# A change to a kernel

A Trainium2 kernel in raw Bass. Each change is traced through the code before it is run; then its result is given, and at the end why.

## The inputs

From the reference program:

~~~python
kernel_name = 'mk_seq_preln_d2_jaxref_r4_4d40c8'
~~~

The reference program's inputs, by name, type and shape:

~~~text
L0_attn_x: float32 [8, 512, 256]
L0_attn_wq: float32 [256, 256]
L0_attn_bq: float32 [256]
L0_attn_wk: float32 [256, 256]
L0_attn_bk: float32 [256]
L0_attn_wv: float32 [256, 256]
L0_attn_bv: float32 [256]
L0_attn_wo: float32 [256, 256]
L0_attn_bo: float32 [256]
L0_attn_cos: float32 [800, 16]
L0_attn_sin: float32 [800, 16]
L0_ffn_router_weight: float32 [256, 8]
L0_ffn_w1: float32 [8, 256, 704]
L0_ffn_w2: float32 [8, 352, 256]
L1_attn_ln_g: float32 [256]
L1_attn_ln_b: float32 [256]
L1_attn_W_in: float32 [1024, 256]
L1_attn_conv_w: float32 [512, 1, 4]
L1_attn_conv_b: float32 [512]
L1_attn_W_x: float32 [48, 512]
L1_attn_W_dt: float32 [512, 16]
L1_attn_b_dt: float32 [512]
L1_attn_A_log: float32 [512, 16]
L1_attn_Dp: float32 [512]
L1_attn_W_out: float32 [256, 512]
L1_ffn_gate_W: float32 [256, 8]
L1_ffn_gate_b: float32 [8]
L1_ffn_expert_W: float32 [8, 256, 256]
L1_ffn_expert_b: float32 [8, 256]
~~~

## The kernel

This version passes the check below. Parts that the changes do not touch are left out, as marked.

~~~python
from contextlib import ExitStack
import numpy as np
import concourse.bass as bass
from concourse import mybir
ALU = mybir.AluOpType
ACT = mybir.ActivationFunctionType
AX = mybir.AxisListType
F32 = mybir.dt.float32
F32R = mybir.dt.float32r
P = 128
D = 256
NB, T = 8, 512
NT = NB * T // P
NH = 16
DK = D // NH
NJ = D // DK
SCALE = DK ** -0.5
HEADS = (0, 2, 1, 3)
def wait(eng, sem, value):
    if not isinstance(value, int) or value > 0:
        eng.wait_ge(sem, value)
def attention_phase(nc, all_sems, A, x_out):
    with ExitStack() as ctx:
        sb = lambda name, shape, dt=F32: ctx.enter_context(nc.sbuf_tensor("at_" + name, shape, dt))
        sem = lambda name: all_sems("at_" + name)
        x_in = A["x"]
        ident = sb("ident", [P, P])
        cosb, sinb, signb = (sb(n, [P, D]) for n in ("cosb", "sinb", "signb"))
        cols = sb("cols", [P, 11])
        bqk = sb("bqk", [P, 4])
        wraw = sb("wraw", [P, 2, 2, D])
        wrot = sb("wrot", [P, 2, D])
        w_hi = sb("w_hi", [P, 2, 2, D], F32R)
        w_lo = sb("w_lo", [P, 2, 2, D], F32R)
# ... lines 35 to 38 left out
        eps = sb("eps", [P, 1])
        xin = sb("xin", [P, 4, D])
        stats = sb("stats", [P, 6])
# ... lines 42 to 53 stand in the diff
        mx = sb("mx", [P, 2, 16])
        nm = sb("nm", [4, 512])
        nm_parts = sb("nm_parts", [4, 2, 512], F32R)
        probs = sb("probs", [P, 4, 4, 512])
        oc = sb("oc", [P, 512])
        sums = sb("sums", [P, 512])
# ... lines 60 to 66 stand in the diff
        o_ps = ctx.enter_context(nc.psum_tensor("at_o_ps", [P, 512], F32))
        f_ps = ctx.enter_context(nc.psum_tensor("at_f_ps", [P, 512], F32))
        w_in, wprep, const_set = sem("w_in"), sem("wprep"), sem("const_set")
        x_loaded = [sem(f"x_loaded{r}") for r in range(4)]
        stats_done, aggr_done = sem("stats_done"), sem("aggr_done")
        ln_done, rsq_done = sem("ln_done"), sem("rsq_done")
        pool_chain = sem("pool_chain")
# ... lines 74 to 80 stand in the diff
        mT_ready, nm_made, nm_hi_ready, nm_ready, nm_stored, nm_rows = (sem(n) for n in ("mT_ready", "nm_made", "nm_hi_ready", "nm_ready", "nm_stored", "nm_rows"))
# ... lines 82 to 90 stand in the diff
                first = [(ident, A["ident"]), (cosb, A["cosb"]), (sinb, A["sinb"]), (signb, A["signb"]),
                         (cols, A["at_cols"]), (wv, A["wvT"].rearrange("(k c) e -> c k e", k=2)),
                         (bvt, A["bvt"]), (wo, A["wo_pad"]), (bo, A["bo_rep"])]
                for dst, src in first:
                    sp.dma_start(dst[tuple(slice(None) for _ in dst.shape)], src).then_inc(w_in, 16)
                for m in range(2):
                    if m:
                        sp.wait_ge(wprep, 5)
                    for v, n in enumerate((("wqT", "wqTs"), ("wkT", "wkTs"))[m]):
                        sp.dma_start(wraw[:, v, :, :], A[n].rearrange("(k c) e -> c k e", k=2)).then_inc(w_in, 16)
                def load_stack(u):
                    r, n = u % 4, u // 4
# ... lines 103 to 114 stand in the diff
                    wait(sp, nm_rows, 32 * (u - 3))
                    sp.dma_start(nscr[r].rearrange("s h (c n) -> c (s h) n", c=4),
                                 nm_parts[:, :, :].bitcast(F32).rearrange("c s (h n) -> c (s h) n", h=4)).then_inc(nm_stored, 16)
                    sp.wait_ge(nm_stored, 16 * (u + 1))
                    for half in range(2):
# ... lines 120 to 146 stand in the diff
                        n = t // 4
                        wait(sp, x_stored, 16 * (n - 1))
                        sp.dma_start(xo[:, n % 2, :, :], x_in[n * 4 * P:(n + 1) * 4 * P, :].rearrange("(k p) c -> p k c", p=P)).then_inc(xo_loaded, 16)
                sp.wait_ge(x_stored, 16 * NB)
            @block.gpsimd
            def _(pool):
                fills = [(eps[:, :], 1e-5), (vau[:, :, :, :, :], 1.0), (qst[:, :, :, :].bitcast(F32), 0.0)]
                fills += [(kst[a:a + 32, :, :, :].bitcast(F32), v) for a, v in ((0, 0.0), (32, 1.0), (64, 0.0), (96, 1.0))]
                for n, (dst, value) in enumerate(fills):
                    wait(pool, const_set, n)
                    pool.memset(dst, value).then_inc(const_set, 1)
                def chain(ins, count):
# ... lines 159 to 189 stand in the diff
                        chain(pool.tensor_tensor(a, y, y, ALU.mult), 5 * u + 1)
                        chain(pool.tensor_tensor(b, v, eps[:, :], ALU.add), 5 * u + 2)
                        chain(pool.tensor_tensor(a, a, b, ALU.mult), 5 * u + 3)
                        chain(pool.tensor_scalar(a, a, -0.5, 1.5, ALU.mult, ALU.add), 5 * u + 4)
                        chain(pool.tensor_tensor(y, y, a, ALU.mult), 5 * u + 5)
                    if t % 4 == 3 and tile(t) is not None:
                        n = t // 4
                        pool.wait_ge(xo_loaded, 16 * (n + 1))
                        bo_all = bo[:, :].unsqueeze(1).broadcast_to([P, 4, D])
                        pool.tensor_tensor(xo[:, n % 2, :, :], xo[:, n % 2, :, :], bo_all, ALU.add).then_inc(xo_biased, 1)
            @block.scalar
            def _(act):
# ... lines 202 to 208 left out
                for t in SLOTS:
                    for k in range(16):
                        if tile(t) is not None:
                            exp(t, k)
                        if k == 3 and (u := tile(t - 1)) is not None:
                            act.wait_ge(pv_done, 4 * u + 4)
                            wait(act, oT_ready, u)
                            act.activation(oc[:, :], o_ps[:, :], ACT.Copy).then_inc(oc_ready, 1)
                        if k == 5 and (u := tile(t + 1)) is not None:
                            act.wait_ge(mT_ready, u + 1)
                            wait(act, nm_ready, u)
                            act.activation(nm[:, :], f_ps[0:4, :], ACT.Copy, scale=-1.0).then_inc(nm_made, 1)
                        if k == 8 and (u := tile(t - 1)) is not None:
                            act.wait_ge(sums_ready, u + 1)
                            act.activation(rsum[:, 0, :], sums[:, :], ACT.Ln).then_inc(lsum_done, 1)
                        if k == 9 and (u := tile(t - 1)) is not None:
# ... lines 225 to 242 stand in the diff
                def link(ins):
                    done[0] += 1
                    ins.then_inc(wprep, 1)
                    dve.wait_ge(wprep, done[0])
                dve.wait_ge(w_in, 16 * 11)
                link(dve.tensor_tensor(sinb[:, :], sinb[:, :], signb[:, :], ALU.mult))
                for m in range(2):
                    if m:
                        dve.wait_ge(w_in, 16 * 13)
                    for kt in range(2):
                        link(dve.tensor_tensor(wraw[:, 1, kt, :], wraw[:, 1, kt, :], sinb[:, :], ALU.mult)) if kt == 0 else \
                            dve.tensor_tensor(wraw[:, 1, kt, :], wraw[:, 1, kt, :], sinb[:, :], ALU.mult).then_inc(wprep, 1)
                    done[0] += 1
                    cos2 = cosb[:, :].unsqueeze(1).broadcast_to([P, 2, D])
                    dve.wait_ge(wprep, done[0])
                    link(dve.tensor_tensor(wrot[:, :, :], wraw[:, 0, :, :], cos2, ALU.mult))
                    link(dve.tensor_tensor(wrot[:, :, :], wrot[:, :, :], wraw[:, 1, :, :], ALU.add))
                    link(dve.tensor_copy(w_hi[:, m, :, :], wrot[:, :, :]))
                    link(dve.tensor_tensor(w_lo[:, m, :, :], wrot[:, :, :], w_hi[:, m, :, :], ALU.subtract))
                link(dve.tensor_tensor(cols[:, 9:10], cols[:, 9:10], cols[:, 10:11], ALU.mult))
                link(dve.tensor_scalar(cols[:, 4:8], cols[:, 4:8], cols[:, 9:10], None, ALU.mult))
                link(dve.tensor_scalar(bqk[:, :], cols[:, 0:4], cols[:, 8:9], None, ALU.mult))
                link(dve.tensor_tensor(bqk[:, :], bqk[:, :], cols[:, 4:8], ALU.add))
# ... lines 266 to 275 left out
                for t in SLOTS:
                    ahead = tile(t + 2)
                    if (p := tile(t - 6)) is not None:
                        n, a = p // 4, p % 4
                        dve.wait_ge(xo_biased, n + 1)
# ... lines 281 to 293 stand in the diff
                    max_pair(ahead, 2)
                    if (u := tile(t - 1)) is not None:
# ... lines 296 to 311 stand in the diff
                        dve.wait_ge(v_ps_ready, u + 1)
                        wait(dve, pv_done, 4 * (u - 3))
# ... lines 314 to 319 stand in the diff
            def _(pe):
                pe.wait_ge(w_in, 16 * 13)
                pe.wait_ge(wprep, 17)
                pe.wait_ge(const_set, 7)
                def of_head(stack, r, h, rows, chunk=None):
                    half = slice(64 * (h // 2), 64 * (h // 2) + rows)
                    return stack[half, r, h % 2, :] if chunk is None else stack[half, r, h % 2, chunk * P:(chunk + 1) * P]
# ... lines 327 to 332 left out
                def scores(u, m):
                    if m == 0:
                        pe.wait_ge(stack_ready[u % 4], 192 * (u // 4 + 1))
# ... lines 336 to 340 left out
                def values(t, c):
                    pe.wait_ge(exp_done, 16 * t + 4 * c + 4)
                    if c == 0:
                        wait(pe, oc_ready, t)
                        pe.wait_ge(v_ready, t + 1)
# ... lines 346 to 348 left out
                def maxima_T(u):
                    pe.wait_ge(max_done, 8 * u + 8)
# ... lines 351 to 377 stand in the diff
                    pe.wait_ge(oT_ready, 4 * n + 4)
# ... lines 379 to 385 stand in the diff
                            scores_T(t, k)
                        if k % 2 and (u := tile(t + 2)) is not None:
                            scores(u, k // 2)
                        if k == 2 and (u := tile(t - 1)) is not None:
# ... lines 390 to 412 stand in the diff
    def begin(self, n):
        self.base, self.count = n * self.per_batch, 0
# ... lines 415 to 422 left out
def batch_slots(eng, slot):
    slot(-1, 1, (0, 0))
    slot(0, 0, (1, 1))
    with eng.Fori(0, (NB - 2) // 2) as i:
        slot(2 * i + 1, 1, (2 * i + 2, 0))
        slot(2 * i + 2, 0, (2 * i + 3, 1))
    slot(NB - 1, 1, None)
def dve_normalise(dve, steps, passed, x, xn, stats, mv, rs, eps, var_ready, rs_ready, xn_ready, n, part):
# ... lines 431 to 439 left out
    else:
# ... lines 441 to 443 left out
        steps(dve.tensor_scalar(b, v, eps, None, ALU.add))
        steps(dve.tensor_tensor(a, a, b, ALU.mult))
        steps(dve.tensor_scalar(a, a, -0.5, 1.5, ALU.mult, ALU.add))
        steps(dve.tensor_tensor(rs[:, 3, :], y, a, ALU.mult))
        for k in range(4):
            last = dve.tensor_scalar(xn[:, k, :], x[:, k, :], mv[:, k, 0:1], rs[:, 3, k:k + 1], ALU.subtract, ALU.mult)
        last.then_inc(xn_ready, 1)
def dve_top2(dve, steps, p, order, work, small, both=True):
    bc = lambda s: s.unsqueeze(2).broadcast_to([P, 4, 8])
    m, m1, c = work[:, 0], work[:, 1], work[:, 2]
    steps(dve.tensor_reduce(small[:, 0, :], p, AX.X, ALU.add))
# ... lines 455 to 457 left out
    for r, mask in enumerate((m, m1)):
# ... lines 459 to 463 left out
        if r == 0:
            left = work[:, 3]
            steps(dve.scalar_tensor_tensor(left, mask, -2.0, p, ALU.mult, ALU.add))
    if not both:
        return m, m1
    steps(dve.tensor_tensor(m, m, m1, ALU.add))
    return m
def moe_swiglu_phase(nc, sem, A, x_in, x_out):
    E, F = 8, 352
    FT = [(0, 128), (128, 128), (256, 96)]
    SLOTS = 2 * NT + E
    STRIDE = 6
    N_STEPS = 4 + 3 + 5 + 1 + 14 + 1
    with ExitStack() as ctx:
        sb = lambda name, shape, dt=F32: ctx.enter_context(nc.sbuf_tensor("m0_" + name, shape, dt))
        ident = sb("ident", [P, P])
# ... lines 480 to 484 left out
        steps_of = sb("steps_of", [P, NT])
        slot_no = sb("slot_no", [1, SLOTS])
        eps = sb("eps", [P, 1])
        x = sb("x", [P, 2, 4, D])
        xn = sb("xn", [P, 2, 4, D])
        stats, mv, rs = sb("stats", [P, 4, 6]), sb("mv", [P, 4, 2]), sb("rs", [P, 4, 4])
        xT = sb("xT", [P, 2, T])
        work, small = sb("work", [P, 4, 4, E]), sb("small", [P, 4, 4])
        route = sb("route", [P, 3, 4, E])
        both = sb("both", [P, 4, E])
        routes = sb("routes", [P, 5, NT, E])
        upto = sb("upto", [P, E, NT])
        cmp = sb("cmp", [P, E, NT])
        ends, starts, ntiles = (sb(q, [P, E]) for q in ("ends", "starts", "ntiles"))
        row = sb("row", [P, NT, E])
        scr2 = sb("scr2", [P, NT, E])
        pos_f, pos = sb("pos_f", [P, NT, 2]), sb("pos", [P, NT, 2], mybir.dt.int32)
        prob = sb("prob", [P, NT, 2])
        expert_f, expert = sb("expert_f", [1, SLOTS]), sb("expert", [1, SLOTS], mybir.dt.int32)
        lcmp = sb("lcmp", [1, SLOTS, E])
# ... lines 505 to 507 left out
        xs = xn
# ... lines 509 to 513 left out
        xs_d = nc.dram_tensor("m0_xs_list", (SLOTS * P, D), F32, kind="Internal").ap()
        o_d = nc.dram_tensor("m0_o_list", (SLOTS * P, D), F32, kind="Internal").ap()
        xn_d = nc.dram_tensor("m0_xn_rows", (NB * T, D), F32, kind="Internal").ap()
        y_ps = ctx.enter_context(nc.psum_tensor("m0_y_ps", [P, 2, 2, 512], F32))
        f_ps = ctx.enter_context(nc.psum_tensor("m0_f_ps", [P, 2, T], F32))
        o_ps = ctx.enter_context(nc.psum_tensor("m0_o_ps", [P, 512], F32))
        r_ps = ctx.enter_context(nc.psum_tensor("m0_r_ps", [P, 512], F32))
        names = """const_in w_hi w_ready steps var_ready ln_ready rs_ready xn_ready xn_stored xT_ps xT_ready logits z_ready
                   exp_ready both_ready ranks routed const_set zeroed gsteps expert_set idx_ready
                   xs_ps hi_ready lo_ready y_ready silu_ready g_ready gT_ps gT_hi_ready gT_lo_ready o_ready o_copied half x_done x_stored"""
        S = {q: sem("m0_" + q) for q in names.split()}
# ... lines 525 to 544 left out
        def batches(eng, slot):
            slot(0, 0)
            slot(1, 1)
            with eng.Fori(1, NB // 2) as i:
                slot(2 * i, 0)
                slot(2 * i + 1, 1)
        def ahead_batches(eng, slot):
            slot(0, 0)
            slot(1, 1)
            with eng.Fori(1, NB // 2 - 1) as i:
# ... lines 555 to 561 left out
        with nc.Block() as block:
            @block.sync
            def _(sp):
                sp.dma_start(x[:, 0, :, :], x_in[0:T, :].rearrange("(k p) c -> p k c", p=P)).then_inc(x_loaded[0], 16)
                for dst, src in ((ident[:, :], A["ident"]), (rw[:, :, :], A["m0_rw"]), (order[:, :, :], A["order"]), (tri[:, :, :], A["tri"]),
                                 (steps_of[:, :], A["steps_of"]), (slot_no[:, :], A["slot_no"])):
                    sp.dma_start(dst, src).then_inc(S["const_in"], 16)
                sp.dma_start(x[:, 1, :, :], x_in[T:2 * T, :].rearrange("(k p) c -> p k c", p=P)).then_inc(x_loaded[1], 16)
                def slot(n, b):
                    for j, (r, parts) in enumerate(pieces(n, b)):
                        wait(sp, S["w_ready"], 3 * n + j - 1)
                        for dst, src, _, _ in parts:
                            sp.dma_start(dst, src).then_inc(w_in[r], 16)
                    sp.wait_ge(S["xn_ready"], n + 1)
                    sp.dma_start(xn_d[bass.ds(n * T, T), :].rearrange("(k p) c -> p k c", p=P), xn[:, b, :, :]).then_inc(S["xn_stored"], 16)
# ... lines 577 to 586 left out
                sp.wait_ge(S["xn_stored"], 16 * NB)
                sp.wait_ge(S["zeroed"], 16 * (SLOTS // 4))
            @block.gpsimd
            def _(pool):
                pool.memset(eps[:, :], 1e-5).then_inc(S["const_set"], 1)
                pool.memset(rows_b[:, :, :], 0.0).then_inc(S["const_set"], 1)
                def slot(n, b):
                    for j, (r, parts) in enumerate(pieces(n, b)):
                        pool.wait_ge(S["w_hi"], 3 * n + j + 1)
# ... lines 596 to 600 left out
            def _(act):
                act.preload_act_table_set("natural_log_exp_and_others")
                act.wait_ge(S["const_set"], 1)
                def split(n, b, j):
                    r, parts = list(pieces(n, b))[j]
# ... lines 606 to 609 left out
                    last.then_inc(S["w_hi"], 1)
                def slot(n, b):
# ... lines 612 to 618 left out
                    act.activation(xT[:, :, :], f_ps[:, :, :], ACT.Copy).then_inc(S["xT_ready"], 1)
# ... lines 620 to 625 left out
            def _(dve):
                steps = Steps(dve, S["steps"], N_STEPS)
                dve.wait_ge(S["const_in"], 16 * 6)
                def slot(n, b):
# ... lines 630 to 642 left out
                    dve.tensor_tensor(route[:, 0, :, :], z_in, small[:, 0, :].unsqueeze(2).broadcast_to([P, 4, E]), ALU.subtract).then_inc(S["z_ready"], 1)
                    dve.wait_ge(S["exp_ready"], n + 1)
                    first, second = dve_top2(dve, steps, route[:, 0, :, :], order[:, :, :], work, small, both=False)
# ... lines 646 to 648 left out
                    dve.tensor_tensor(both[:, :, :], first, second, ALU.add).then_inc(S["both_ready"], 1)
# ... lines 650 to 658 left out
            def _(pe):
                pe.wait_ge(S["const_in"], 16 * 6)
                def slot(n, b):
# ... lines 662 to 667 left out
                    pe.wait_ge(S["xT_ready"], n + 1)
# ... lines 669 to 707 left out
        with nc.Block() as block:
            @block.sync
            def _(sp):
                def slot(n, b):
                    if not is_int(n) or n > 1:
                        sp.wait_ge(scattered[b], 8 * parity_count(n, b) - 128)
                    sp.dma_start(xn[:, b, :, :], xn_d[bass.ds(n * T, T), :].rearrange("(k p) c -> p k c", p=P)).then_inc(xs_loaded[b], 16)
# ... lines 715 to 724 left out
            def _(pool):
                def slot(n, b):
# ... lines 727 to 730 left out
                    for k in range(4):
                        for c in range(2):
                            pool.indirect_dma_start(xs_d, bass.IndirectOffsetOnAxis(ap=idx[:, b, k, c:c + 1], axis=0), xn[:, b, k, :], None).then_inc(scattered[b], 16)
                batches(pool, slot)
                for r in range(2):
                    pool.wait_ge(scattered[r], 64 * NB)
        with nc.Block() as block:
# ... lines 738 to 745 left out
            def tile(t, lag):
                t = t + lag
                return None if is_int(t) and not 0 <= t < SLOTS else t
# ... lines 749 to 755 left out
            def _(sp):
# ... lines 757 to 764 left out
                for r in range(2):
                    sp.wait_ge(o_stored[r], 16 * (SLOTS // 2))
            @block.scalar
            def _(act):
                def slot(t, r, k=None):
                    if (q := tile(t, 1)) is not None:
                        act.wait_ge(S["xs_ps"], q + 1)
                        wait(act, S["y_ready"], q - 1)
                        act.activation(xsT_hi[:, 1 - r, :, :], f_ps[:, 0, 0:2 * P].rearrange("p (k t) -> p k t", k=2), ACT.Copy).then_inc(S["hi_ready"], 1)
# ... lines 774 to 777 left out
                    if (q := tile(t, -1)) is not None:
# ... lines 779 to 781 left out
                        act.activation(gT_hi[0:96, 1 - r, 2, :], gT_in(2, 3), ACT.Copy).then_inc(S["gT_hi_ready"], 1)
                slots(act, slot)
            @block.vector
            def _(dve):
                def slot(t, r, k=None):
                    if (q := tile(t, 1)) is not None:
                        dve.wait_ge(S["hi_ready"], q + 1)
                        dve.tensor_tensor(xsT_lo[:, 1 - r, :, :], f_ps[:, 0, 0:2 * P].rearrange("p (k t) -> p k t", k=2), xsT_hi[:, 1 - r, :, :],
                                          ALU.subtract).then_inc(S["lo_ready"], 1)
# ... lines 791 to 793 left out
                    if (q := tile(t, -1)) is not None:
                        dve.wait_ge(S["gT_hi_ready"], q + 1)
                        dve.tensor_tensor(gT_lo[:, 1 - r, 0:2, :], gT_in(0, 2), gT_hi[:, 1 - r, 0:2, :], ALU.subtract)
                        dve.tensor_tensor(gT_lo[0:96, 1 - r, 2, :], gT_in(2, 3), gT_hi[0:96, 1 - r, 2, :], ALU.subtract).then_inc(S["gT_lo_ready"], 1)
# ... lines 798 to 804 left out
            def _(pe):
# ... lines 806 to 809 left out
                def slot(t, r, k=None):
# ... lines 811 to 819 left out
                    if (q := tile(t, 0)) is not None:
# ... lines 821 to 823 left out
                        for half in range(2):
                            parts = [(xt, w, kt) for kt in range(2) for xt, w in ((xsT_hi, w1_hi), (xsT_lo, w1_hi), (xsT_hi, w1_lo))]
# ... lines 826 to 835 left out
                    if (q := tile(t, -2)) is not None:
# ... lines 837 to 839 left out
                        parts = [(gg, w, f) for f in range(3) for gg, w in ((gT_hi, w2_hi), (gT_lo, w2_hi), (gT_hi, w2_lo))]
# ... lines 841 to 846 left out
        with nc.Block() as block:
            rows_in = [[xn[:, 0], xn[:, 1]], [xT[:, :, :].rearrange("p k (a c) -> p (k a) c", a=2), rows_b]]
            @block.sync
            def _(sp):
# ... lines 851 to 861 left out
                sp.wait_ge(S["x_stored"], 16 * NB)
            @block.gpsimd
            def _(pool):
                def slot(n, b):
                    pool.wait_ge(S["idx_ready"], NB + n + 1)
# ... lines 867 to 876 left out
            def _(dve):
# ... lines 878 to 884 left out
                def add(n, b):
                    dve.wait_ge(tiles_loaded[b], 16 * (SLOTS // 2) + parity_count(n, b))
                    dve.wait_ge(gathered[b], 8 * parity_count(n, b))
                    dve.wait_ge(S["idx_ready"], NB + n + 1)
                    for c in range(2):
                        for k in range(4):
                            ins = dve.scalar_tensor_tensor(x[:, b, k, :], rows_in[b][c][:, k, :], pr[:, b, k, c:c + 1], x[:, b, k, :], ALU.mult, ALU.add)
                        if c == 0:
                            ins.then_inc(S["half"], 1)
                            dve.wait_ge(S["half"], n + 1)
# ... lines 895 to 901 left out
def moe_linear_phase(nc, sem, A, x_in, x_out):
    E, PAIRS = 8, 4
    DVE_AT, ACT_AT, PE_AT, LOW_AT = (3, 5, 10, 11), (4, 9, 11, 15), (9, 11, 15), 10
    N_STEPS = 4 + 3 + 5 + 3 + 15 + 4
    with ExitStack() as ctx:
        sb = lambda name, shape, dt=F32: ctx.enter_context(nc.sbuf_tensor("m1_" + name, shape, dt))
        ident = sb("ident", [P, P])
        w_hi, w_lo = (sb(f"w_{s}", [P, PAIRS, 2, 2 * D], F32R) for s in ("hi", "lo"))
# ... lines 910 to 916 left out
        xn = sb("xn", [P, 4, D])
        stats, mv, rs = sb("stats", [P, 4, 6]), sb("mv", [P, 4, 2]), sb("rs", [P, 4, 4])
        xT = sb("xT", [P, 2, T])
        xT_hi, xT_lo = (sb(f"xT_{s}", [P, 2, 2, T], F32R) for s in ("hi", "lo"))
# ... lines 921 to 926 left out
        f_ps = ctx.enter_context(nc.psum_tensor("m1_f_ps", [P, 2, T], F32))
# ... lines 928 to 937 left out
        def low(pool, n, b):
            pool.wait_ge(xT_ready, n + 1)
            pool.wait_ge(xT_hi_ready, n + 1)
            if not isinstance(n, int) or n > 1:
                pool.wait_ge(o_ready, UNITS * (n - 1))
            pool.tensor_tensor(xT_lo[:, b, :, :], xT[:, :, :], xT_hi[:, b, :, :], ALU.subtract).then_inc(xT_lo_ready, 1)
        with nc.Block() as block:
            @block.sync
            def _(sp):
                sp.dma_start(x[:, 0, :, :], x_in[0:T, :].rearrange("(k p) c -> p k c", p=P)).then_inc(x_loaded[0], 16)
                for dst, src in ((ident[:, :], A["ident"]), (gw[:, :, :], A["m1_gw"]), (gb[:, :], A["m1_gb"]), (eb[:, :], A["m1_eb"]),
                                 (order[:, :, :], A["order"])):
                    sp.dma_start(dst, src).then_inc(const_in, 16)
# ... lines 951 to 966 left out
                sp.wait_ge(x_stored, 16 * NB)
            @block.gpsimd
            def _(pool):
                pool.memset(eps[:, :], 1e-5).then_inc(const_set, 1)
                low(pool, 0, 0)
                for e in range(PAIRS):
                    pool.wait_ge(w_hi_s, e + 1)
                    pool.tensor_tensor(w_lo[:, e, :, :], raw[:, e, :, :], w_hi[:, e, :, :], ALU.subtract).then_inc(w_ready, 1)
                def add_odd(n, b, u):
                    k, e = u // PAIRS, u % PAIRS
                    for j in (e - 1, e):
                        if j > 0:
# ... lines 979 to 981 left out
                            pool.tensor_tensor(odd[:, k, :], odd[:, k, :], odd_in[:, j - 1, :], ALU.add).then_inc(odd_added, 1)
                    if e == PAIRS - 1:
                        pool.wait_ge(odd_added, q + 1)
                        pool.wait_ge(acc_done, UNITS // 2 * n + 2 * (k + 1))
                        pool.tensor_tensor(x[:, b, k, :], x[:, b, k, :], odd[:, k, :], ALU.add).then_inc(tile_done, 1)
# ... lines 987 to 996 left out
            def _(act):
                act.preload_act_table_set("natural_log_exp_and_others")
                act.wait_ge(const_set, 1)
                def before(n, b, part):
# ... lines 1001 to 1006 left out
                    if part == 1:
                        act.wait_ge(xT_ps, n + 1)
                        wait(act, xT_lo_ready, n)
# ... lines 1010 to 1012 left out
                        act.activation(xT[:, :, :], f_ps[:, :, :], ACT.Copy).then_inc(xT_ready, 1)
                        act.activation(xT_hi[:, b, :, :], f_ps[:, :, :], ACT.Copy).then_inc(xT_hi_ready, 1)
# ... lines 1015 to 1017 left out
                    if part == 3:
# ... lines 1019 to 1021 left out
                        act.activation(combT[:, b, :], f_ps[0:E, 0, :], ACT.Copy).then_inc(combT_ready, 1)
# ... lines 1023 to 1035 left out
                def slot(n, b, following):
                    if isinstance(n, int) and n < 0:
                        for part in range(3):
                            before(0, 0, part)
                        for e in range(PAIRS):
                            if e == 0:
                                act.wait_ge(w_in, 16 * PAIRS)
                            act.activation(w_hi[:, e, :, :], raw[:, e, :, :], ACT.Copy).then_inc(w_hi_s, 1)
# ... lines 1044 to 1053 left out
            def _(dve):
                steps = Steps(dve, steps_s, N_STEPS)
                dve.wait_ge(const_in, 80)
                def before(n, b, part):
# ... lines 1058 to 1065 left out
                    if part == 2:
# ... lines 1067 to 1072 left out
                        dve.tensor_tensor(p[:, :, :], p[:, :, :], bc(small[:, 0, :]), ALU.subtract).then_inc(z_ready, 1)
# ... lines 1074 to 1084 left out
                def accumulate(n, b, u):
# ... lines 1086 to 1088 left out
                    if u % PAIRS == 0 and k % 2 == 0:
                        dve.wait_ge(b_ready, 2 * n + k // 2 + 1)
                        dve.tensor_tensor(x[:, b, k:k + 2, :], b_ps[:, k // 2, :].rearrange("p (a c) -> p a c", a=2), x[:, b, k:k + 2, :],
                                          ALU.add).then_inc(b_added, 1)
# ... lines 1093 to 1117 left out
            def _(pe):
                pe.wait_ge(const_in, 80)
                def before(n, b, part):
# ... lines 1121 to 1127 left out
                    if part == 1:
                        pe.wait_ge(xT_hi_ready, n + 1)
# ... lines 1130 to 1138 left out
                def slot(n, b, following):
# ... lines 1140 to 1143 left out
                    pe.wait_ge(xT_lo_ready, n + 1)
                    pe.wait_ge(combT_ready, n + 1)
                    for u in range(UNITS):
# ... lines 1147 to 1159 left out
                        parts = [(xt, w, kt) for kt in range(2) for xt, w in ((xT_hi, w_hi), (xT_lo, w_hi), (xT_hi, w_lo))]
# ... lines 1161 to 1167 left out
DS, DTR = 16, 16
ND = DI // P
# ... lines 1170 to 1182 left out
def mamba_phase(nc, sem, A, x_in, x_out):
    with ExitStack() as ctx:
        sb = lambda name, shape, dt=F32: ctx.enter_context(nc.sbuf_tensor("mb_" + name, shape, dt))
        ident = sb("ident", [P, P])
# ... lines 1187 to 1197 left out
        xn = sb("xn", [P, 4, D])
# ... lines 1199 to 1213 left out
        scr = nc.dram_tensor("mb_scr", (2, 2 * DS, T), F32, kind="Internal").ap()
# ... lines 1215 to 1217 left out
        f_ps = ctx.enter_context(nc.psum_tensor("mb_f_ps", [P, 2, T], F32))
# ... lines 1219 to 1222 left out
        S = {q: sem("mb_" + q) for q in names.split()}
# ... lines 1224 to 1235 left out
        def fill(n, kind, i):
# ... lines 1237 to 1241 left out
            if isinstance(n, int):
                parts = [before(m) for m in range(-1, n)] + [before(n, at)]
                return bank, sum(p[0] for p in parts), sum(p[1] for p in parts) + 1
            parts = [before(-1), before(0), before(1, at)]
# ... lines 1246 to 1253 left out
        def slots(eng, unit, run, lag=0, end=None):
            every = range(ND * NP)
            def slot(n, b, _):
                first = isinstance(n, int) and n < 0
# ... lines 1258 to 1279 left out
        with nc.Block() as block:
            @block.sync
            def _(sp):
# ... lines 1283 to 1286 left out
                for dst, src in ((ident[:, :], A["ident"]), (cols[:, :, 0:7], A["mb_cols"]), (lnc[:, :, :], A["mb_ln"]), (a_neg[:, :, :], A["mb_alog"]),
# ... lines 1288 to 1290 left out
                    sp.dma_start(dst, src).then_inc(S["const_in"], 16)
# ... lines 1292 to 1342 left out
            def _(act):
# ... lines 1344 to 1366 left out
                def run(kind, i, n, m, b):
                    if kind in ("z", "tr", "xi", "conv", "dt", "dt0"):
                        bank, used, ready = fill(n, kind, i)
# ... lines 1370 to 1427 left out
            def _(dve):
# ... lines 1429 to 1466 left out
                def run(kind, i, n, m, b):
                    if kind in ("out", "tr"):
                        bank, used, ready = fill(n, kind, i)
# ... lines 1470 to 1512 left out
            def _(pe):
# ... lines 1514 to 1531 left out
                def run(kind, i, n, m, b):
# ... lines 1533 to 1543 left out
                    bank, used, ready = fill(n, kind, i)
                    out = f_ps[:, bank, :]
                    wait(pe, f_used[bank], used)
                    if kind == "out":
                        pe.wait_ge(S["y_lo_ready"], ND * m + ND)
                        for a in range(2):
                            tok = slice((2 * i + a) * P, (2 * i + a + 1) * P)
                            parts = [(yy, w, d) for d in range(ND) for yy, w in ((y_hi, wo_hi), (y_lo, wo_hi), (y_hi, wo_lo))]
                            for c, (yy, w, d) in enumerate(parts):
                                last = pe.matmul(out[:, a * D:(a + 1) * D], yy[:, d, tok], w[:, d, :], start=(c == 0), stop=(c == 3 * ND - 1))
                    elif kind in ("xi", "z"):
# ... lines 1555 to 1558 left out
                        parts = [(w, h, kt) for kt in range(2) for w, h in ((wi_hi, hT_hi), (wi_lo, hT_hi), (wi_hi, hT_lo))]
# ... lines 1560 to 1581 left out
def four_phases(nc, A, x4):
    x1, x2, x3 = (nc.dram_tensor(f"x{i}", (NB * T, D), F32, kind="Internal").ap() for i in (1, 2, 3))
    passed = nc.alloc_semaphore(name="passed")
    phases = ((attention_phase, (x1,)), (moe_swiglu_phase, (x1, x2)), (mamba_phase, (x2, x3)), (moe_linear_phase, (x3, x4)))
    for phase, ends in phases:
        used = []
        def sem(name):
            if name == "passed":
                return passed
            used.append(nc.alloc_semaphore(name=name))
            return used[-1]
# ... lines 1593 to 1646 left out
~~~

## The check

Each version is built for the chip and then run in the instruction-level simulator with its race detector on. The run must end, and the outputs must be finite and agree with the reference within bounds. A version can fail by a data race, a semaphore race, a deadlock, NaN or inf, wrong values, a read of memory that it has not written, or a refusal by the build. The simulator fills memory that was never written with NaN and refuses most reads of bytes that still belong to an earlier tile.

## Change 1, to the kernel above

~~~diff
--- before.py
+++ after.py
@@ -42,12 +42,12 @@
         mv = sb("mv", [P, 4, 2])
         rs = sb("rs", [P, 4, 4])
         xn = sb("xn", [P, D])
-        xT = sb("xT", [P, 4, 2, P])
-        xT_hi = sb("xT_hi", [P, 2, P], F32R)
-        xT_lo = sb("xT_lo", [P, 2, P], F32R)
-        qk = sb("qk", [P, 4, P])
-        qk_hi = sb("qk_hi", [P, 4, P], F32R)
-        qk_lo = sb("qk_lo", [P, 4, P], F32R)
+        xT = sb("xT", [P, 4, 2, T])
+        xT_hi = sb("xT_hi", [P, 2, 2, T], F32R)
+        xT_lo = sb("xT_lo", [P, 2, 2, T], F32R)
+        qk = sb("qk", [P, 2, T])
+        qk_hi = sb("qk_hi", [P, 2, T], F32R)
+        qk_lo = sb("qk_lo", [P, 2, T], F32R)
         qst = sb("qst", [P, 4, 2, 512], F32R)
         kst = sb("kst", [P, 4, 2, 512], F32R)
         vau = sb("vau", [P, 4, 4, 4, 32])
@@ -60,7 +60,7 @@
         rsum = sb("rsum", [P, 2, 512])
         oT = sb("oT", [P, 2, 4, 512])
         xo = sb("xo", [P, 2, 4, D])
-        scr = nc.dram_tensor("at_scr", (4, 2, 2, DK, 4, NJ, 32), F32, kind="Internal").ap()
+        scr = nc.dram_tensor("at_scr", (2, 2, 2, DK, NH, NJ, 32), F32, kind="Internal").ap()
         nscr = nc.dram_tensor("at_nscr", (4, 2, 4, 512), F32, kind="Internal").ap()
         s_ps = ctx.enter_context(nc.psum_tensor("at_s_ps", [P, 2, 2, 512], F32))
         t_ps = ctx.enter_context(nc.psum_tensor("at_t_ps", [P, 2, 512], F32))
@@ -74,7 +74,7 @@
         xn_ready = sem("xn_ready")
         xT_ps_ready, xT_ready, xT_hi_ready, xT_lo_ready = (sem(n) for n in ("xT_ps_ready", "xT_ready", "xT_hi_ready", "xT_lo_ready"))
         qk_ps_ready, qk_ready, qk_hi_ready, qk_lo_ready = (sem(n) for n in ("qk_ps_ready", "qk_ready", "qk_hi_ready", "qk_lo_ready"))
-        scr_written = sem("scr_written")
+        scr_written = [[sem(f"scr_written{n}{b}") for b in range(2)] for n in range(2)]
         stack_ready = [sem(f"stack_ready{r}") for r in range(4)]
         v_ps_ready, v_ready = sem("v_ps_ready"), sem("v_ready")
         s_ready, max_done = sem("s_ready"), sem("max_done")
@@ -82,9 +82,12 @@
         t_ready, exp_done, pv_done = sem("t_ready"), sem("exp_done"), sem("pv_done")
         oc_ready, sums_ready, lsum_done, rsum_ready, oT_ready = (sem(n) for n in ("oc_ready", "sums_ready", "lsum_done", "rsum_ready", "oT_ready"))
         xo_loaded, xo_biased, wo_ready, xo_ready, x_stored = (sem(n) for n in ("xo_loaded", "xo_biased", "wo_ready", "xo_ready", "x_stored"))
-        SLOTS = range(-8, NT + 6)
+        SLOTS = range(-15, NT + 6)
         def tile(t):
             return t if 0 <= t < NT else None
+        def chunk(t):
+            q = t + 8
+            return q if 0 <= q < 4 * NB else None
         with nc.Block() as block:
             @block.sync
             def _(sp):
@@ -103,12 +106,13 @@
                     if u == 0:
                         sp.wait_ge(const_set, 7)
                     wait(sp, t_ready, 16 * (u - 3))
-                    sp.wait_ge(scr_written, 128 * (u + 1))
+                    for b in range(2):
+                        sp.wait_ge(scr_written[n % 2][b], 64 * (n // 2 + 1))
                     for kind, m, st, at in ((0, 0, qst, 0), (0, 0, qst, 32), (0, 1, kst, 0), (0, 1, kst, 16), (1, 0, qst, 16), (1, 1, kst, 32)):
                         for half in range(2):
                             row = 64 * half + at
                             sp.dma_start(st[row:row + 16, r, :, :].bitcast(F32).rearrange("d h n -> d (h n)"),
-                                         scr[r, kind, m, :, 2 * half:2 * half + 2].rearrange("d h j k -> d (h j k)")).then_inc(stack_ready[r], 16)
+                                         scr[n % 2, kind, m, :, 4 * r + 2 * half:4 * r + 2 * half + 2].rearrange("d h j k -> d (h j k)")).then_inc(stack_ready[r], 16)
                 def load_maxima(u):
                     r = u % 4
                     sp.wait_ge(nm_ready, u + 1)
@@ -120,27 +124,29 @@
                         at = 64 * half + 48
                         sp.dma_start(qst[at:at + 2, r, :, :].bitcast(F32).rearrange("s h n -> s (h n)"),
                                      nscr[r, :, 2 * half:2 * half + 2].rearrange("s h n -> s (h n)")).then_inc(nm_rows, 16)
-                def write_scratch(u):
-                    r, n = u % 4, u // 4
-                    wait(sp, stack_ready[r], 192 * n)
-                    for kind, src, ready in ((0, qk_hi, qk_hi_ready), (1, qk_lo, qk_lo_ready)):
-                        sp.wait_ge(ready, u + 1)
-                        for a in range(4):
-                            to = scr[r, kind, a // 2, :, :, 8 * (a % 2):8 * (a % 2) + 8, :].rearrange("d h j k -> j d h k")
-                            sp.dma_start(to, src[:, a, :].bitcast(F32)).then_inc(scr_written, 16)
+                def write_scratch(q):
+                    n, a = q // 4, q % 4
+                    if a == 0:
+                        for r in range(4):
+                            wait(sp, stack_ready[r], 192 * (n - 1))
+                    to = lambda kind: scr[n % 2, kind, a // 2, :, :, 8 * (a % 2):8 * (a % 2) + 8, :].rearrange("d h j k -> j d h k")
+                    sp.wait_ge(qk_hi_ready, q + 1)
+                    sp.dma_start(to(0), qk_hi[:, q % 2, :].bitcast(F32)).then_inc(scr_written[n % 2][a % 2], 16)
+                    sp.wait_ge(qk_lo_ready, q + 1)
+                    sp.dma_start(to(1), qk_lo[:, q % 2, :].bitcast(F32)).then_inc(scr_written[n % 2][a % 2], 16)
                 def store(n):
                     sp.wait_ge(xo_ready, 4 * (n + 1))
                     sp.dma_start(x_out[n * 4 * P:(n + 1) * 4 * P, :].rearrange("(k p) c -> p k c", p=P), xo[:, n % 2, :, :]).then_inc(x_stored, 16)
                 for t in SLOTS:
                     if (u := tile(t + 3)) is not None:
                         load_stack(u)
-                    if (u := tile(t + 8)) is not None:
+                    if (u := tile(t + 15)) is not None:
                         wait(sp, xn_ready, u - 3)
                         sp.dma_start(xin[:, u % 4, :], x_in[u * P:(u + 1) * P, :]).then_inc(x_loaded[u % 4], 16)
                     if (u := tile(t + 1)) is not None:
                         load_maxima(u)
-                    if (u := tile(t + 4)) is not None:
-                        write_scratch(u)
+                    if (q := chunk(t)) is not None:
+                        write_scratch(q)
                     if t % 4 == 1 and t >= 9:
                         store((t - 9) // 4)
                     if t % 4 == 2 and tile(t) is not None:
@@ -159,31 +165,33 @@
                     ins.then_inc(pool_chain, 1)
                     pool.wait_ge(pool_chain, count)
                 for t in SLOTS:
-                    if (u := tile(t + 4)) is not None:
+                    if (u := tile(t + 11)) is not None:
+                        n, cols_u = u // 4, slice((u % 4) * P, (u % 4 + 1) * P)
                         pool.wait_ge(xT_ready, u + 1)
-                        wait(pool, qk_ps_ready, u)
-                        pool.tensor_copy(xT_hi[:, :, :], xT[:, u % 4, :, :]).then_inc(xT_hi_ready, 1)
+                        wait(pool, qk_ps_ready, 4 * (n - 1))
+                        pool.tensor_copy(xT_hi[:, n % 2, :, cols_u], xT[:, n % 4, :, cols_u]).then_inc(xT_hi_ready, 1)
                         pool.wait_ge(xT_hi_ready, u + 1)
-                        pool.tensor_tensor(xT_lo[:, :, :], xT[:, u % 4, :, :], xT_hi[:, :, :], ALU.subtract).then_inc(xT_lo_ready, 1)
+                        pool.tensor_tensor(xT_lo[:, n % 2, :, cols_u], xT[:, n % 4, :, cols_u], xT_hi[:, n % 2, :, cols_u], ALU.subtract).then_inc(xT_lo_ready, 1)
                     if (u := tile(t + 1)) is not None:
                         pool.wait_ge(nm_made, u + 1)
                         wait(pool, nm_stored, 16 * u)
                         pool.tensor_copy(nm_parts[:, 0, :], nm[:, :]).then_inc(nm_hi_ready, 1)
                         pool.wait_ge(nm_hi_ready, u + 1)
                         pool.tensor_tensor(nm_parts[:, 1, :], nm[:, :], nm_parts[:, 0, :], ALU.subtract).then_inc(nm_ready, 1)
-                    if (u := tile(t + 4)) is not None:
-                        pool.wait_ge(qk_ready, u + 1)
-                        wait(pool, scr_written, 128 * u)
-                        pool.tensor_copy(qk_hi[:, :, :], qk[:, :, :]).then_inc(qk_hi_ready, 1)
-                        pool.wait_ge(qk_hi_ready, u + 1)
-                        pool.tensor_tensor(qk_lo[:, :, :], qk[:, :, :], qk_hi[:, :, :], ALU.subtract).then_inc(qk_lo_ready, 1)
+                    if (q := chunk(t)) is not None:
+                        b = q % 2
+                        pool.wait_ge(qk_ready, q + 1)
+                        wait(pool, scr_written[(q - 2) // 4 % 2][b], 64 * ((q - 2) // 8) + 32 * ((q - 2) % 4 // 2 + 1) if q > 1 else 0)
+                        pool.tensor_copy(qk_hi[:, b, :], qk[:, b, :]).then_inc(qk_hi_ready, 1)
+                        pool.wait_ge(qk_hi_ready, q + 1)
+                        pool.tensor_tensor(qk_lo[:, b, :], qk[:, b, :], qk_hi[:, b, :], ALU.subtract).then_inc(qk_lo_ready, 1)
                     if (u := tile(t - 1)) is not None:
                         n, r = u // 4, u % 4
                         pool.wait_ge(rsum_ready, u + 1)
                         wait(pool, wo_ready, 4 * (n - 1))
                         pool.tensor_tensor(oT[:, n % 2, r, :].rearrange("p (k j) -> p j k", j=NJ), oc[:, :].rearrange("p (j k) -> p j k", j=NJ),
                                            rsum[:, 1, :].rearrange("p (j k) -> p j k", j=NJ), ALU.mult).then_inc(oT_ready, 1)
-                    if (u := tile(t + 7)) is not None:
+                    if (u := tile(t + 14)) is not None:
                         p = u % 4
                         pool.wait_ge(rsq_done, u + 1)
                         y, v, a, b = rs[:, p, 1:2], mv[:, p, 1:2], rs[:, p, 2:3], rs[:, p, 3:4]
@@ -225,18 +233,13 @@
                             act.wait_ge(lsum_done, u + 1)
                             wait(act, oT_ready, u)
                             act.activation(rsum[:, 1, :], rsum[:, 0, :], ACT.Exp, scale=-1.0).then_inc(rsum_ready, 1)
-                        if k == 11 and (u := tile(t + 7)) is not None:
+                        if k == 11 and (u := tile(t + 14)) is not None:
                             act.wait_ge(aggr_done, u + 1)
                             wait(act, xn_ready, u - 3)
                             act.activation(rs[:, u % 4, 0:1], mv[:, u % 4, 1:2], ACT.Ln, bias=eps[:, :]).then_inc(ln_done, 1)
-                        if k == 12 and (u := tile(t + 7)) is not None:
+                        if k == 12 and (u := tile(t + 14)) is not None:
                             act.wait_ge(ln_done, u + 1)
                             act.activation(rs[:, u % 4, 1:2], rs[:, u % 4, 0:1], ACT.Exp, scale=-0.5).then_inc(rsq_done, 1)
-                        if k == 13 and (u := tile(t + 5)) is not None:
-                            act.wait_ge(xT_ps_ready, u + 1)
-                            wait(act, xT_lo_ready, u - 3)
-                            wait(act, v_ps_ready, u - 3)
-                            act.activation(xT[:, u % 4, :, :], f_ps[:, 0:2 * P].rearrange("p (k t) -> p k t", k=2), ACT.Copy).then_inc(xT_ready, 1)
             @block.vector
             def _(dve):
                 done = [0]
@@ -281,13 +284,13 @@
                         dve.wait_ge(wo_ready, p + 1)
                         dve.tensor_tensor(xo[:, n % 2, a, :], f_ps[:, 0:D], xo[:, n % 2, a, :], ALU.add).then_inc(xo_ready, 1)
                     max_pair(ahead, 0)
-                    if (u := tile(t + 5)) is not None:
+                    if (u := tile(t + 12)) is not None:
                         dve.wait_ge(pool_chain, 5 * u + 5)
                         wait(dve, xT_ps_ready, u)
                         dve.tensor_scalar(xn[:, :], xin[:, u % 4, :], mv[:, u % 4, 0:1], rs[:, u % 4, 1:2],
                                           ALU.subtract, ALU.mult).then_inc(xn_ready, 1)
                     max_pair(ahead, 1)
-                    if (u := tile(t + 7)) is not None:
+                    if (u := tile(t + 14)) is not None:
                         dve.wait_ge(x_loaded[u % 4], 16 * (u // 4 + 1))
                         wait(dve, aggr_done, u)
                         dve.bn_stats(stats[:, :], xin[:, u % 4, :]).then_inc(stats_done, 1)
@@ -296,16 +299,15 @@
                         dve.wait_ge(oc_ready, u + 1)
                         wait(dve, lsum_done, u)
                         dve.stream_shuffle(sums[:, :], oc[:, :], [16 + q % 16 for q in range(32)]).then_inc(sums_ready, 1)
-                    if (u := tile(t + 7)) is not None:
+                    if (u := tile(t + 14)) is not None:
                         dve.wait_ge(stats_done, u + 1)
                         wait(dve, xn_ready, u - 3)
                         dve.bn_aggr(mv[:, u % 4, :], stats[:, :]).then_inc(aggr_done, 1)
                     max_pair(ahead, 3)
-                    if (u := tile(t + 4)) is not None:
-                        dve.wait_ge(qk_ps_ready, u + 1)
-                        wait(dve, qk_lo_ready, u)
-                        b_all = bqk[:, :].unsqueeze(2).broadcast_to([P, 4, P])
-                        dve.tensor_tensor(qk[:, :, :], f_ps[:, :].rearrange("p (a t) -> p a t", a=4), b_all, ALU.add).then_inc(qk_ready, 1)
+                    if (q := chunk(t)) is not None:
+                        dve.wait_ge(qk_ps_ready, q + 1)
+                        wait(dve, qk_lo_ready, q - 1)
+                        dve.tensor_scalar(qk[:, q % 2, :], f_ps[:, :], bqk[:, q % 4:q % 4 + 1], None, ALU.add).then_inc(qk_ready, 1)
                     max_pair(ahead, 4)
                     max_pair(ahead, 5)
                     if (u := tile(t + 2)) is not None:
@@ -314,6 +316,12 @@
                         v_in = f_ps[:, 0:256].rearrange("p (h c d) -> p h c d", h=4, d=DK)
                         v_b = bvt[:, :].rearrange("p (c d) -> p c d", d=DK).unsqueeze(1).broadcast_to([P, 4, 4, DK])
                         dve.tensor_tensor(vau[:, u % 4, :, :, 0:DK], v_in, v_b, ALU.add).then_inc(v_ready, 1)
+                    if (u := tile(t + 12)) is not None:
+                        dve.wait_ge(xT_ps_ready, u + 1)
+                        wait(dve, xT_lo_ready, u - 15)
+                        wait(dve, v_ps_ready, u - 15)
+                        dve.tensor_copy(xT[:, u // 4 % 4, :, (u % 4) * P:(u % 4 + 1) * P],
+                                        f_ps[:, 2 * P:4 * P].rearrange("p (k t) -> p k t", k=2)).then_inc(xT_ready, 1)
                     max_pair(ahead, 6)
                     max_pair(ahead, 7)
             @block.tensor
@@ -351,27 +359,26 @@
                     for h in range(4):
                         last = pe.transpose(f_ps[0:4, h * P:(h + 1) * P], mx[:, u % 2, 4 * h:4 * h + 4], ident[:, :])
                     last.then_inc(mT_ready, 1)
-                def queries_keys(u):
-                    pe.wait_ge(xT_lo_ready, u + 1)
-                    for a in range(4):
-                        m, et = a // 2, a % 2
-                        parts = [(wt, xt, kt) for kt in range(2) for wt, xt in ((w_hi, xT_hi), (w_lo, xT_hi), (w_hi, xT_lo))]
-                        for n3, (wt, xt, kt) in enumerate(parts):
-                            last = pe.matmul(f_ps[:, a * P:(a + 1) * P], wt[:, m, kt, et * P:(et + 1) * P], xt[:, kt, :],
-                                             start=(n3 == 0), stop=(n3 == 5))
+                def queries_keys(q):
+                    n, a = q // 4, q % 4
+                    m, et = a // 2, a % 2
+                    pe.wait_ge(xT_lo_ready, 4 * n + 4)
+                    parts = [(wt, xt, kt) for kt in range(2) for wt, xt in ((w_hi, xT_hi), (w_lo, xT_hi), (w_hi, xT_lo))]
+                    for n3, (wt, xt, kt) in enumerate(parts):
+                        last = pe.matmul(f_ps[:, :], wt[:, m, kt, et * P:(et + 1) * P], xt[:, n % 2, kt, :], start=(n3 == 0), stop=(n3 == 5))
                     last.then_inc(qk_ps_ready, 1)
                 def project_values(u):
                     for h in range(4):
                         for kt in range(2):
                             for jj in range(4):
                                 wv_j = wv[:, kt, :].rearrange("p (c j d) -> p j c d", c=4, j=4)[:, jj, :, :]
-                                last = pe.matmul(f_ps[32 * jj:32 * jj + 32, 64 * h:64 * h + 64], xT[:, u % 4, kt, 32 * h:32 * h + 32],
+                                last = pe.matmul(f_ps[32 * jj:32 * jj + 32, 64 * h:64 * h + 64], xT[:, u // 4 % 4, kt, u % 4 * P + 32 * h:u % 4 * P + 32 * h + 32],
                                                  wv_j, start=(kt == 0), stop=(kt == 1), skip_group_check=True)
                     last.then_inc(v_ps_ready, 1)
                 def tokens_T(u):
                     pe.wait_ge(xn_ready, u + 1)
                     for kt in range(2):
-                        last = pe.transpose(f_ps[:, kt * P:(kt + 1) * P], xn[:, kt * P:(kt + 1) * P], ident[:, :])
+                        last = pe.transpose(f_ps[:, (2 + kt) * P:(3 + kt) * P], xn[:, kt * P:(kt + 1) * P], ident[:, :])
                     last.then_inc(xT_ps_ready, 1)
                 def project_out(p):
                     n, a = p // 4, p % 4
@@ -379,7 +386,7 @@
                     for gg in range(4):
                         last = pe.matmul(f_ps[:, 0:D], oT[:, n % 2, gg, a * P:(a + 1) * P], wo[:, gg, :], start=(gg == 0), stop=(gg == 3))
                     last.then_inc(wo_ready, 1)
-                f_free = None
+                f_free = ()
                 for t in SLOTS:
                     for k in range(16):
                         if tile(t) is not None:
@@ -390,23 +397,26 @@
                             values(u, 3)
                         if k in (6, 10, 14) and tile(t) is not None:
                             values(t, (k - 6) // 4)
-                        if k in (4, 7, 10, 12, 15) and f_free:
-                            pe.wait_ge(*f_free)
+                        if k in (4, 8, 11, 15):
+                            for free in f_free:
+                                pe.wait_ge(*free)
                         if k == 4 and (u := tile(t + 1)) is not None:
                             maxima_T(u)
-                            f_free = nm_made, u + 1
-                        if k == 7 and (u := tile(t + 4)) is not None:
-                            queries_keys(u)
-                            f_free = qk_ready, u + 1
-                        if k == 10 and (u := tile(t + 2)) is not None:
-                            project_values(u)
-                            f_free = v_ready, u + 1
-                        if k == 12 and (u := tile(t + 5)) is not None:
-                            tokens_T(u)
-                            f_free = xT_ready, u + 1
+                            f_free = ((nm_made, u + 1),)
+                        if k == 8 and (q := chunk(t)) is not None:
+                            queries_keys(q)
+                            f_free = ((qk_ready, q + 1),)
+                        if k == 11:
+                            first, last = tile(t + 2), tile(t + 12)
+                            if first is not None:
+                                project_values(first)
+                            if last is not None:
+                                tokens_T(last)
+                            done = [(s, u + 1) for s, u in ((v_ready, first), (xT_ready, last)) if u is not None]
+                            f_free = done or f_free
                         if k == 15 and (u := tile(t - 5)) is not None:
                             project_out(u)
-                            f_free = xo_ready, u + 1
+                            f_free = ((xo_ready, u + 1),)
 class Steps:
     def __init__(self, eng, sem, per_batch):
         self.eng, self.sem, self.per_batch = eng, sem, per_batch
~~~

### Trace

1. The hunks in order.
 - Tiles: `xT` becomes a ring of four batches of [2, T], `xT_hi`/`xT_lo` a ring of two batches, `qk`/`qk_hi`/`qk_lo` a ring of two 512-column chunks.
 - `scr` becomes two batch halves with 16 heads' worth of token groups.
 - `scr_written` becomes four semaphores, by batch parity and chunk parity.
 - `SLOTS` starts at -15, and `chunk(t)` gives q = t + 8 in 0..31.
 - SP: `load_stack` waits on two semaphores, `write_scratch` goes by chunk, and `xin` loads at t+15.
 - Pool: the split of `xT` is at t+11, the split of `qk` by chunk, the Newton step at t+14.
 - ACT: the Ln and Exp are at t+14, and the copy of `f_ps` to `xT` is removed.
 - DVE: `xn` at t+12, statistics at t+14, `qk` by chunk, and a new `xT` copy from `f_ps[:, 2 * P:4 * P]`.
 - PE: one chunk per `queries_keys`, tokens transposed into the upper half of `f_ps`, k points 4, 8, 11, 15, with `project_values` and `tokens_T` both at k == 11.

2. Space. Growth is 12288 + 2×7168 + 3×2048 = 32768 bytes per partition. The printed tiles, plus about 7.4 KB for the left-out weights as inferred from their uses, come to about 184 KiB, against the roughly 208 KiB usable that the Trainium skill's SBUF page gives. The margin is over 20 KiB.

3. Does the `xin`/`mv`/`rs` pipeline hold? Tile u loads at slot u-15, has statistics and the Newton step at u-14, and `xn` at u-12. The load waits for `xn_ready` u-3, so tile u-4 has been consumed; `mv` and `rs` have the same guard. For u=0 all guards are skipped; for u=16 the load at t=1 needs 13, given at slot 0. Closed.

4. `xT` ring. Tile u is written at slot u-12 after `wait(dve, xT_lo_ready, u - 15)` and `wait(dve, v_ps_ready, u - 15)`, which mean tile u-16, the former holder of those columns, has been read by Pool and PE. For u=16 (t=4) `project_values(0)` ran at t=-2. `project_values` has no direct wait on `xT_ready`, but PE passed `pe.wait_ge(xT_lo_ready, 4 * n + 4)` for that batch at t=4n-8, well before t=4n-2. Closed.

5. `xT_hi`/`xT_lo`. Batch n overwrites batch n-2 after `wait(pool, qk_ps_ready, 4 * (n - 1))`, the count of all chunks through batch n-2. For n=2 it waits for 4, the chunks of batch 0, last issued at t=-5, while Pool reaches tile 8 at t=-3. Tile 4n+3 is split at t=4n-8 ahead of Pool's other work in that slot, and `queries_keys(4n)` is in the same slot. No cycle there.

6. Scratch layout. Column f of a chunk is token f of the batch, so f = 32h + k with h = 4r + h'. The write view is `j d h k` of sizes 8, 16, 16, 32, which is 128 rows of 512. The load takes `4 * r + 2 * half` for two groups, 2×16×32 = 1024 columns, matching two rows of 512. `bqk[:, q % 4:q % 4 + 1]` is column a as before. Values agree.

7. Scratch semaphores. Each batch adds 2 chunks × 2 DMAs × 16 = 64 to each of `scr_written[n % 2][0..1]`. `load_stack` wants 64×(n//2+1): for n=0, 64; n=2, 128; n=7, 256. Batch n+1 uses the other parity; batch n+2 first writes at t=4n, after `load_stack(4n+3)` in SP order. Pool's wait at q=2 is sem [0][0] at 32; at q=4, [0][0] at 64; at q=10, [0][0] at 96. Could chunk q's increments fill the count for q-2? Chunk q's DMA waits for `qk_hi_ready` q+1, which comes after Pool's wait. No ambiguity.
 The reuse of a `scr` half waits for all four `stack_ready[r]` at 192×(n-1). At n=2, t=0, each r has had exactly one load issued, the last by `load_stack(3)` in the same slot just before. Closed.

8. `qk` buffers. DVE at q waits for `qk_lo_ready` q-1, so Pool is done with q-2; Pool waits for the two stores of q-2. Closed. `tensor_scalar` reads one PSUM tensor and a [P,1] SBUF scalar; legal. The matmul is 512 fp32 columns, one bank.

9. Deadlock. In slot t, DVE runs pairs 0..3, then `qk`, pairs 4 and 5, values, `xT`, pairs 6 and 7. PE issues scores 0..3 by k=7 ahead of chunk k=8, score 5 at k=11 ahead of `project_values`, score 6 at k=13. PE's wait at k=15 for `v_ready` and `xT_ready` falls on DVE work ahead of pair 6. `tokens_T` needs `xn_ready`, issued after pair 0. At k=8 PE waits for `nm_made`, which ACT gives at k=5. Pool's chunk split follows DVE's in that slot, and SP's store follows it. No cycle appears; the left-out bodies of `max_pair` and `exp` are unseen.

10. The `f_ps` bank. `f_ps` is [P, 512] fp32, 2 KiB per partition, exactly one bank. At k == 11 PE runs `project_values(first)`, whose last matmul does `last.then_inc(v_ps_ready, 1)`, and then at once `tokens_T(last)`, which writes `f_ps[:, (2 + kt) * P:(3 + kt) * P]`. What separates the two? The removed code had k=10 and k=12, with `pe.wait_ge(*f_free)` on `v_ready` between them. Now the `f_free` loop runs only once, before both.

11. DVE side: `dve.wait_ge(v_ps_ready, u + 1)`, then a `tensor_tensor` reading `f_ps[:, 0:256]` over all 128 partitions. It does not wait for `xT_ps_ready`; that wait comes in the next block. PE's only wait in `tokens_T` is `xn_ready`, given earlier in the DVE slot. So DVE's read of columns 0..255 and PE's transposes into columns 256..511 are unordered. First case: t=-2, `first`=0, `last`=10. Middle: t=8, 10 and 20. Last: t=19, 21 and 31.

12. Are disjoint columns enough? The Trainium skill's PSUM page says two engines on one bank and 32-partition quadrant at once collide even at different addresses, with disjoint columns measured, and that the hardware neither arbitrates nor stalls. Both accesses cover all four quadrants. By bytes there is no overlap, and the transposes do not disturb the finished value sums, so only a bank-level check sees it; the check's race heading includes bank conflicts.

13. Other `f_ps` hand-overs: maxima to chunk is guarded by `nm_made`, chunk to k=11 by `qk_ready`, k=11 to k=15 by both members of `done`, and k=15 to the next k=4 by `xo_ready`. While `tokens_T` runs alone, t=-12..-3, there is no value read. Only the pair inside k == 11 is open.

14. Weighing. Rings, counts, layout, space and order of waits all close. The one open fault is the bank shared by DVE's value read and PE's token transposes, unordered from t=-2 to t=19, and likely to coincide since DVE is released by the very increment after which PE goes on. The forecast is a PSUM bank conflict, reported as a data race; the remaining doubt is whether disjoint columns of the bank are reported.

Verdict before the run: it fails with a data race (chance of passing: 33 in 100).

### Result

The version failed with a data race.

~~~text
PsumBankConflict: PSUM bank conflict (core 0): DVE READ(at_f_ps) and the earlier PE WRITE(at_f_ps) both use PSUM bank 7, partitions 0-31, and nothing orders them: the earlier instruction is PE instruction #108 and engine DVE is only synchronized with PE instructions through #106.
Prior Instruction I-5454 :  PE Matmult out=[dt.float32@at_f_ps_set+384:[[512, 128], [1, 128]]] in=[dt.float32@at_ident_set:[[128, 128], [1, 128]], dt.float32@at_xn_set+128:[[256, 128], [1, 128]]] start_tensor_calc=True stop_tensor_calc=True is_transpose=True tile_size=(128, 128) tile_position=(0, 0)  update:S[at_xT_ps_ready]++1
Current Instruction I-4139 : DVE TensorTensor wait:S[at_v_ps_ready]>=1 out=[dt.float32@at_vau_set:[[2048, 128], [32, 16], [1, 16]]] in=[dt.float32@at_f_ps_set:[[512, 128], [1, 256]], dt.float32@at_bvt_set:[[64, 128], [0, 4], [1, 64]]] op=AluOpType.add  update:S[at_v_ready]++1
~~~

## Trying a fix

Steps 10 and 11 found this fault at t=-2: PE #108 is the transpose of `tokens_T(10)` at offset +384, while the DVE value read waits only for `v_ps_ready`>=1, hence PE #106. That read must also wait for `xT_ps_ready`, which keeps both PE fills together.

~~~diff
--- before.py
+++ after.py
@@ -313,4 +313,6 @@
                     if (u := tile(t + 2)) is not None:
                         dve.wait_ge(v_ps_ready, u + 1)
+                        if (w := tile(t + 12)) is not None:
+                            dve.wait_ge(xT_ps_ready, w + 1)
                         wait(dve, pv_done, 4 * (u - 3))
                         v_in = f_ps[:, 0:256].rearrange("p (h c d) -> p h c d", h=4, d=DK)
~~~

DVE now reads bank 7 only after both PE fills of k == 11, and PE's next write there waits for `v_ready` and `xT_ready`. No cycle arises: `tokens_T` needs only `xn_ready`, given earlier in the DVE slot, and pairs 4 and 5 need scores already issued. From t=20 no transposes follow and the wait is skipped. Space and counts are unchanged; a fault in left-out lines hidden behind this one is the remaining risk. Chance of passing: 87 in 100.

The patched version passed the check.

The pass confirms that the added wait cures the fault: both PE fills now end before DVE reads the value half. The patched version was not run on a chip. The patch gives up the overlap of the value read with the transposes. A wait on `v_ready` before `tokens_T` on PE would be another place. The forecast's words on pairs 4 and 5 rest on the left-out body of `max_pair`.

## Why change 1 failed

The deciding rule is in the Trainium skill's PSUM page: two engines that access one bank and quadrant at the same time collide even at disjoint columns. By that page a chip would be harmed too wherever the two accesses coincide: a `PSUM_COLLISION` error, with colliding reads mostly wrong. Before the change, `v_ready` in `f_free` stood between the value matmuls at k=10 and the transposes at k=12. The failing version was not run on a chip.

The trace in hindsight. The cause was reached: steps 10 and 11 decided it, and both hold. The doubt left in step 14, whether disjoint columns of one bank are reported, is settled by the message: they are.

Recounted: the growth of 32768 bytes, the waits of 32, 64 and 96 in step 7, and the span t=-2 to 19 all agree with the code.

Step 2 rested on a guess at the left-out weight tiles, and step 9 on the unseen bodies of `max_pair` and `exp`. The patched version, with the same tiles and PE order, met neither a space refusal nor a deadlock. No second fault showed.

To carry over. When two PE products are merged into one turn of a PSUM bank, check that each read of the first by another engine is ordered against PE's writes of the second in the same quadrants, even where the columns are disjoint: either the reader waits for PE's last write of that turn, or PE waits for the read before it writes the second product.
